# A change to a kernel

A Trainium2 kernel in raw Bass. Each change is traced through the code before it is run; then its result is given, and at the end why.

## The inputs

The reference program's inputs, by name, type and shape:

~~~text
x: float32 [3125, 256]
src: int32 [50000]
dst: int32 [50000]
edge_attr_64: float32 [50000, 64]
L0_gnn_W1: float32 [64, 256]
L0_gnn_b1: float32 [256]
L0_gnn_W2: float32 [256, 256]
L0_gnn_b2: float32 [256]
L0_gnn_U1: float32 [512, 256]
L0_gnn_c1: float32 [256]
L0_gnn_U2: float32 [256, 256]
L0_gnn_c2: float32 [256]
L0_mix_wq: float32 [256, 256]
L0_mix_wk: float32 [256, 256]
L0_mix_wv: float32 [256, 256]
L0_mix_wo: float32 [256, 256]
L0_mix_bo: float32 [256]
L0_mix_ln_k_g: float32 [64]
L0_mix_ln_k_b: float32 [64]
L0_mix_ln_v_g: float32 [64]
L0_mix_ln_v_b: float32 [64]
L0_ffn_gate_w: float32 [256, 16]
L0_ffn_gate_b: float32 [16]
L0_ffn_w1: float32 [16, 256, 512]
L0_ffn_w2: float32 [16, 256, 512]
L0_ffn_w3: float32 [16, 512, 256]
~~~

## The kernel

This version passes the check below. Parts that the changes do not touch are left out, as marked.

~~~python
import concourse.bass as bass
import concourse.mybir as mybir
from contextlib import ExitStack
f32 = mybir.dt.float32
f32r = mybir.dt.float32r
i32 = mybir.dt.int32
ALU = mybir.AluOpType
ACT = mybir.ActivationFunctionType
X = mybir.AxisListType.X
P = 128
N, D, E, RB = 3125, 256, 50000, 64
DC = D // P
NT = -(-N // P)
NP = NT * P
LAST = N - (NT - 1) * P
EG = 512
ET = EG // P
# ... lines 18 to 20 left out
FW = 2 * W
NW = -(-NP // FW)
AW = NW * FW
FAR = 1 << 20
HEADS, HD = 4, 64
NX, HF = 16, 512
HC = HF // P
SB = 256
CHUNKS = ((0, 6), (6, 12), (12, 16), (16, 20), (20, NT))
NB = -(-NT // 2)
# ... lines 31 to 42 stand in the diff
XB = 4
HB = 4
CAPB = (2 * N - NX) // SB + NX
CAPB += CAPB % 2
LOWP = (2 * N - 1) // (2 * SB)
NS = CAPB * SB // P
# ... lines 49 to 53 left out
def ds(start, size):
    return bass.ds(start, size)
# ... lines 56 to 64 left out
def steps(eng, n0, a, b, body):
    if type(n0) is int:
# ... lines 67 to 73 left out
def gps_layer(nc, x_d, src_d, dst_d, first_d, rbf_d, W1_d, b1_d, W2_d, b2_d, U1_d, c1_d, U2_d, c2_d,
# ... lines 75 to 77 left out
    acc_d = nc.dram_tensor("out_rows", (NP + SB, D), f32).ap()
    ctx = ExitStack()
    with ctx:
        def sb(name, shape, dt=f32):
            return ctx.enter_context(nc.sbuf_tensor(name, shape, dt))
        def sem(name):
            return ctx.enter_context(nc.semaphore(name))
        ident = sb("ident", [P, P])
        ones = sb("ones", [P, P])
        before = sb("before", [P, P])
        iota = sb("iota", [P, FW])
        spare = sb("spare", [P, NS])
        valid = sb("valid", [P, 1])
        tok = sb("tok", [P, NT, 2])
# ... lines 92 to 95 left out
        U1 = sb("U1", [P, 2 * DC, D])
# ... lines 97 to 100 left out
        wkv = sb("wkv", [P, DC, 2 * D])
# ... lines 102 to 107 left out
        xnT = sb("xnT", [P, DC, NP])
        st6 = sb("st6", [P, NT, 6])
        mv = sb("mv", [P, NT, 2])
        rstd = sb("rstd", [P, NT])
        v_a = sb("v_a", [P, NT * 8])
# ... lines 113 to 118 left out
        big = sb("big", [P, NT * 2 * D])
        def part(mem, at, *shape):
            size = 1
            for n in shape:
                size *= n
            ap = mem[:, at:at + size]
            if len(shape) == 3:
                return ap.rearrange("p (a b c) -> p a b c", a=shape[0], b=shape[1])
            return ap if len(shape) == 1 else ap.rearrange("p (a b) -> p a b", a=shape[0])
        kvc = part(big, 0, NT, 2 * D)
        agg = part(big, 0, DC, AW)
        EV = DC * AW
        th = [part(big, EV + ET * D * i, ET, D) for i in range(2)]
        hgx = sb("hgx", [P, 2 * ET * D])
        r_v, r_u, r_w = (part(hgx, 1536 + 64 * i, 48) for i in range(3))
        xn = [sb(f"xn{i}", [P, D])[:, :] for i in range(2)] + [part(hgx, 512 + D * i, D) for i in range(2)]
# ... lines 135 to 149 left out
        hids = [[part(fr, 8192 + HC * SB * (2 * i + k), HC, SB) for k in range(2)] for i in range(2)]
# ... lines 151 to 161 left out
        h1f = sb("h1f", [P, DC, EG])
        oh = [sb(f"oh{i}", [P, ET, FW]) for i in range(2)]
        idx = [sb(f"idx{i}", [P, ET], i32) for i in range(2)]
        sq = [h1f[:, i, :] for i in range(2)]
# ... lines 166 to 169 left out
        hflat = h1f[:, :, :].rearrange("p c e -> p (c e)")
        MX = EV + ET * D * 5
        kvt = part(big, MX, DC, P)
        kv_t = part(big, MX + 256, P)
        kv_r = part(big, MX + 384, P)
        A1 = part(big, MX + 512, DC, D)
        kv_s = v_b[:, 0:1]
        sst = [part(hflat, 512 * i, DC, 2 * P) for i in range(2)]
        lg = part(big, EV, NT, NX)
        ohk = part(big, EV + 400, NT, 2, NX)
        t_b = part(big, EV + 1200, NT, 2, NX)
        me, cu = ([part(big, EV + 2000 + 448 * k + NX * (a + r), NX, b - a + 1)
                   for r, (a, b) in enumerate(zip(RCUT, RCUT[1:]))] for k in range(2))
        mask = [part(big, EV + 2896 + 112 * min(r, 1) * 1, NX, b - a + 1)
                for r, (a, b) in enumerate(((0, 6), (12, NT)))]
        t_a = part(big, EV + 3232, 8, NX)
        tcmp = part(big, EV + 3360, CAPB, NX)
        top = part(big, EV + 4000, 2, NT)
        c_e = part(big, EV + 4064, NX)
        cend = part(big, EV + 4080, NX)
        off = part(big, EV + 4096, NX)
        texp_f = part(big, EV + 4112, CAPB)
        rank = part(big, EV + 4160, NT, 2).bitcast(i32)
        slo = part(big, EV + 4224, NT, 2).bitcast(i32)
# ... lines 194 to 201 stand in the diff
        wts = part(hgx, 64, NT, 2)
        exw = part(hgx, 128 + 3 * NS, NT)
        tab = part(hgx, 128, NS).bitcast(i32)
        dest = part(hgx, 128 + NS, NS).bitcast(i32)
        wslot = part(hgx, 128 + 2 * NS, NS)
        tf = [part(big, EV + 128 * i, NS) for i in range(2)]
        upto = wq[:, 0, 0:P]
# ... lines 209 to 215 stand in the diff
        ps = ctx.enter_context(nc.psum_tensor("ps", [P, 8, 512], f32))
        s_par = sem("params_in")
        s_wkv = sem("wkv_in")
# ... lines 219 to 263 left out
        s_gnn = sem("aggregate_done")
# ... lines 265 to 269 left out
        s_ux = sem("xn_parts_done")
# ... lines 271 to 274 left out
        s_uo = sem("u2_done")
        s_x1 = sem("x1_made")
        s_xn2 = sem("xn2_made")
        s_xn2st = [sem(f"xn2_stored{i}") for i in range(XN2B)]
        s_tp2 = sem("xn2_transposed")
# ... lines 280 to 283 left out
        s_cnt = sem("choices_counted")
        s_dif = sem("logit_gap_made")
        s_ex = sem("gap_exp_done")
        s_eq = sem("slot_onehots_made")
        s_hot = sem("slot_tokens_made")
        s_hotw = sem("slot_weights_made")
# ... lines 290 to 296 stand in the diff
        s_wh = [sem(f"w_high{r}") for r in range(3)]
        s_wlo = [sem(f"w_low{r}") for r in range(3)]
        s_sidx = sem("slot_indices_staged")
        s_xs = [sem(f"slot_rows_in{i}") for i in range(2)]
# ... lines 301 to 317 left out
        def _(sp):
            def row(ap, n, parts=P):
                return ap.rearrange("(a n) -> a n", a=1).to_broadcast([parts, n])
# ... lines 321 to 325 left out
            sp.dma_start(basei[:, :], first_d.to_broadcast([P, NG])).then_inc(s_edge, 16)
            sp.dma_start(srcs[:, :], src_d).then_inc(s_src, 16)
            params = [
                (W1[0:RB, :], W1_d), (W1[RB:P, :], W1_d), (W2[:, :, :], W2_d.rearrange("(c p) n -> p c n", p=P)),
                (b1[:, :], b1_d), (b2bc[:, 0, :], row(b2_d, D)), (b2bc[:, 1, :], row(b2_d, D)),
                (U1[:, :, :], U1_d.rearrange("(c p) n -> p c n", p=P)),
                (U2[:, :, :], U2_d.rearrange("(c p) n -> p c n", p=P)),
                (kgb[:, 0, 0:HD], row(kg_d, HD)), (kgb[:, 0, HD:P], row(kg_d, HD)),
                (kgb[:, 1, 0:HD], row(kb_d, HD)), (kgb[:, 1, HD:P], row(kb_d, HD)),
# ... lines 335 to 343 left out
            for t in range(NT):
                sp.wait_ge(s_xn, t + 1)
                sp.dma_start(xn_d[t * P:(t + 1) * P, :], xn[t % XB]).then_inc(s_xnst[t % XB], 16)
                for dst, src in params[2 * t:2 * t + 2]:
                    sp.dma_start(dst, src).then_inc(s_par, 16)
            def edges(n0, h0):
                def load(i, j, p):
                    sp.wait_ge(s_rlo, n0 + i + 1)
                    sp.dma_start(rbf[p][:, :], rbf_d[ds(i, 1), :, :].rearrange("a r e -> (a r) e")).then_inc(s_rbf[p], 16)
# ... lines 353 to 359 left out
            def store_xn2(t):
                sp.wait_ge(s_xn2, t + 1)
                sp.dma_start(xn2_d[t * P:(t + 1) * P, :], xn[t % XN2B]).then_inc(s_xn2st[t % XN2B], 16)
# ... lines 363 to 391 left out
            end = last_pair(sp, lastp)
# ... lines 393 to 396 left out
            for p in range(2):
                sp.wait_ge(s_yst[p], 32 * end + 32)
# ... lines 399 to 401 left out
        def _(pool):
            made = [0]
            def link(ins):
                made[0] += 1
                ins.then_inc(s_pc, 1)
                pool.wait_ge(s_pc, made[0])
# ... lines 408 to 431 left out
            def add_biases(t):
                pool.wait_ge(s_xn, t + 1)
                pool.tensor_tensor(x[:, t, :], x[:, t, :], cb[:, 0, :], ALU.add).then_inc(s_xcb, 1)
# ... lines 435 to 459 left out
            def edges_left():
# ... lines 461 to 466 left out
                pool.tensor_tensor(cover, cover, below, ALU.mult).then_inc(s_left, 1)
# ... lines 468 to 493 left out
            def edges(n0):
                for i in range(NG):
                    pool.wait_ge(s_msg, n0 + max(i + 1, HB))
                    if type(n0) is not int:
                        pool.sem_inc(s_turn, 1)
                    for s in range(ET):
                        col = i * ET + s
                        pool.indirect_dma_start(hg[i % HB][:, s, :], None, xn_d[:, :],
                                                bass.IndirectOffsetOnAxis(srcs[:, col:col + 1], 0))\
# ... lines 503 to 512 left out
            low(U1s, U1[:, :, :])
# ... lines 514 to 516 left out
            def node_low(v, q, n=2):
                for k, (halves, src) in enumerate(((xns[q], xnT), (ags[q], agg))):
                    pool.wait_ge(s_nhi, v * 2 + k + 1)
                    last = low([h[:, :, 0:n * P] for h in halves], src[:, :, ds(v * 2 * P, n * P)])
# ... lines 521 to 535 left out
            node_low(NB - 2, 1)
            silu_low(NB - 3, 0)
# ... lines 538 to 575 stand in the diff
                                            ys[p][:, s, :], None, compute_op=ALU.add).then_inc(s_yst[p], 16)
            pool.sem_inc(s_didx, 2)
# ... lines 578 to 580 left out
            end = last_pair(pool, lastp)
            pool.wait_ge(s_acc, 16 * (len(CHUNKS) + 1))
# ... lines 583 to 586 left out
            with pool.Fori(3, CAPB // 2) as j:
                with pool.If(end > j - 1):
# ... lines 589 to 592 left out
            for k in range(2):
                scatter_slots(end * 2 - 2 + 2 * k, end - 1 + k, 0)
                scatter_slots(end * 2 - 1 + 2 * k, end - 1 + k, 1)
        @block.scalar
        def _(act):
            def row(ap, n, parts=P):
                return ap.rearrange("(a n) -> a n", a=1).to_broadcast([parts, n])
            act.dma_start(wkv[:, :, :], wkvT_d.rearrange("(c p) n -> p c n", p=P)).then_inc(s_wkv, 16)
            act.dma_start(cb[:, 0, :], row(c2_d, D)).then_inc(s_cb, 16)
            act.dma_start(cb[:, 1, :], row(bo_d, D)).then_inc(s_cb, 16)
# ... lines 603 to 607 left out
            def drain_kv(t):
# ... lines 609 to 611 left out
                act.activation(sq[t % 2], ps[:, 2 + t % 2, :], ACT.Square, scale=1.0 / 8).then_inc(s_kvd, 1)
# ... lines 613 to 625 left out
            def edges(n0, h0):
# ... lines 627 to 630 left out
                def silu(i, p):
                    act.wait_ge(s_hlo, n0 + i + 1)
                    for m in range(DC):
                        act.wait_ge(s_w1, (n0 + i) * 2 + 5 + m)
                        act.activation(h1f[:, m, :], ps[:, m, :], ACT.Silu, bias=b1[:, m:m + 1]).then_inc(s_silu, 1)
                    act.wait_ge(s_w2, (n0 + i) * 2 + 2)
                    act.wait_ge(s_silu, (n0 + i) * 2 + 6)
                    act.copy(h1s[p][0], h1f[:, :, :]).then_inc(s_hhi, 1)
                def tanh(i, p):
                    act.wait_ge(s_zb, (n0 + i) * 2 + 6)
                    act.activation(th[p], th[p], ACT.Tanh, scale=0.5).then_inc(s_th, 1)
# ... lines 642 to 669 left out
            def node_high(v, q, n=2, parts=(0, 1)):
                act.wait_ge(s_ux, v + 1)
                for k in parts:
                    act.copy((xns, ags)[k][q][0][:, :, 0:n * P], (xnT, agg)[k][:, :, ds(v * 2 * P, n * P)])\
                        .then_inc(s_nhi, 1)
            def u1_silu(v, q, n=2):
                act.wait_ge(s_u1, v + 1)
                act.wait_ge(s_slo, v + 1)
                for m in range(DC):
                    last = act.activation(sst[q][:, m, 0:n * P], ps[:, q, m * 2 * P:m * 2 * P + n * P], ACT.Silu,
                                          bias=c1[:, m:m + 1])
                last.then_inc(s_us, 1)
                act.wait_ge(s_us, v + 3)
                act.wait_ge(s_uo, v + 1)
                act.copy(sts[q][0][:, :, 0:n * P], sst[q][:, :, 0:n * P]).then_inc(s_shi, 1)
            def copy_xt2(t, i, bank):
                act.wait_ge(s_tp2, t + 3)
                if i < 2:
                    act.wait_ge(s_lg, NT - 2 if t == NT - 1 else t + 1)
                act.copy(xt2[i], ps[:, bank, 0:D].rearrange("p (c q) -> p c q", c=DC)).then_inc(s_xt2, 1)
# ... lines 690 to 695 stand in the diff
            node_high(0, 0, parts=(0,))
            act.wait_ge(s_gnn, 1)
# ... lines 698 to 701 left out
            for v in range(NB):
                if v + 1 < NB:
                    u1_silu(v + 1, (v + 1) % 2, min(2, NT - 2 * v - 2))
                tiles = range(*XN2AT.get(v - 1, (0, 0)))
                late = range(*XN2AT.get(v - 2, (0, 0)))[2:]
# ... lines 707 to 711 left out
                    node_high(v + 3, (v + 3) % 2, min(2, NT - 2 * v - 6))
                for t in tiles[:2]:
# ... lines 714 to 721 stand in the diff
            copy_lg(NT - 3, TAILB[2])
            copy_lg(NT - 2, TAILB[3])
# ... lines 724 to 737 stand in the diff
                if not first:
                    act.wait_ge(*((s_h, i * 4 + 4 + 2 * r + 2) if r < 2 else (s_o, i + 2)))
# ... lines 740 to 752 left out
            def copy_y(i, j, p):
                act.wait_ge(s_o, i + 3)
                if not (type(i) is int and i == p):
                    act.wait_ge(s_yst[p], j * 32)
                for s in range(2):
                    last = act.activation(ys[p][:, s, :], ps[:, 4 + p, s * D:(s + 1) * D], ACT.Copy,
                                          scale=wslot[:, ds(i * 2 + s, 1)])
                last.then_inc(s_y, 1)
            def block_steps(i, j, p, jn, last=False):
# ... lines 762 to 766 left out
                w_high(2, i, j, p, first=(type(i) is int and i == 0))
                if not (type(i) is int and i == 0):
# ... lines 769 to 772 left out
                    w_high(1, i + 1, jn, 1 - p)
            w_high(0, 0, 0, 0, True)
# ... lines 775 to 780 stand in the diff
            act.wait_ge(s_texp, 1)
            end = last_pair(act, lastp)
            with act.Fori(2, CAPB // 2 - 1) as j:
                with act.If(end > j):
                    block_steps(j * 2, j, 0, j)
                    block_steps(j * 2 + 1, j, 1, j + 1)
            block_steps(end * 2, end, 0, end)
            block_steps(end * 2 + 1, end, 1, end + 1, last=True)
            copy_y(end * 2 + 1, end, 1)
        @block.vector
        def _(dve):
            made = [0]
            def link(ins):
                made[0] = made[0] + 1
                ins.then_inc(s_dve, 1)
                dve.wait_ge(s_dve, made[0])
            def rsqrt(y, v, a, b):
                link(dve.tensor_scalar(a.bitcast(i32), v.bitcast(i32), 1, None, ALU.arith_shift_right))
                link(dve.tensor_scalar(y.bitcast(i32), a.bitcast(i32), -1.0, MAGIC, ALU.mult, ALU.add))
                for _ in range(3):
                    link(dve.tensor_tensor(a, y, y, ALU.mult))
                    link(dve.scalar_tensor_tensor(b, a, -0.5, v, ALU.mult, ALU.mult))
                    link(dve.scalar_tensor_tensor(y, b, 1.5, y, ALU.add, ALU.mult))
            def layer_stats(t, n):
                q = slice(t, t + n)
                v = v_c[:, 0:n]
                link(dve.tensor_scalar(v, mv[:, q, 1], EPS, None, ALU.add))
                rsqrt(rstd[:, q], v, v_a[:, 0:n], v_b[:, 0:n])
            def stats(t):
                return dve.bn_stats(st6[:, t, :], x[:, t, :])
            def moments(t):
                return dve.bn_aggr(mv[:, t, :], st6[:, t, :])
            def make_xn(t, nb, ready, stored, used):
                if t >= nb:
                    dve.wait_ge(stored[t % nb], t // nb * 16)
                    dve.wait_ge(used, t - nb + 3)
                dve.tensor_scalar(xn[t % nb], x[:, t, :], mv[:, t, 0:1], rstd[:, t:t + 1],
                                  ALU.subtract, ALU.mult).then_inc(ready, 1)
            def sum_sq(t, p):
                dve.wait_ge(s_kvd, t + 3)
                dve.tensor_reduce(ssq[:, t * 8:t * 8 + 8], sq[p].rearrange("p (h d) -> p h d", d=HD), X, ALU.add)\
# ... lines 822 to 832 left out
            def scale_k(t, p):
                dve.wait_ge(s_kvr, t + 1)
                dve.wait_ge(s_khp, t + 1)
                dve.tensor_tensor(khs[p][:, :, 0:P].rearrange("p j (h d) -> p j h d", d=HD),
                                  kvc[:, t, 0:D].rearrange("p (j h d) -> p j h d", j=2, d=HD),
                                  kvr[:, t * 8:t * 8 + 4].rearrange("p (j h) -> p j h", j=2).unsqueeze(3)
                                  .to_broadcast([P, 2, 2, HD]), ALU.mult).then_inc(s_kh, 1)
# ... lines 840 to 868 left out
            for t in range(NT + KLAG):
# ... lines 870 to 887 left out
                if t == 8:
                    dve.wait_ge(s_left, 1)
                    dve.tensor_reduce(left_p[:, :], cover, X, ALU.add).then_inc(s_cov, 1)
# ... lines 891 to 893 left out
                if t == NT + 3:
                    dve.wait_ge(s_whi, 2)
                    dve.tensor_tensor(W1s[1], W1[:, :], W1s[0].bitcast(f32), ALU.subtract)
                    dve.tensor_tensor(W2s[1], W2[:, :, :], W2s[0].bitcast(f32), ALU.subtract).then_inc(s_wlow, 1)
# ... lines 898 to 924 left out
            def edges(n0, w0, w_n, base, rel_t, mix=(nothing, nothing, nothing)):
# ... lines 926 to 930 left out
                def h1_low(i, p):
                    dve.wait_ge(s_hhi, n0 + i + 1)
                    dve.tensor_tensor(h1s[p][1], h1f[:, :, :], h1s[p][0].bitcast(f32), ALU.subtract).then_inc(s_hlo, 1)
                def bias(i, p):
                    dve.wait_ge(s_w2, (n0 + i) * 2 + 6)
                    dve.tensor_tensor(th[p].rearrange("p (b s) d -> p b (s d)", b=2), ps[:, 2 + 4 * p:4 + 4 * p, :],
                                      b2bc[:, :, :].rearrange("p s d -> p (s d)").unsqueeze(1)
                                      .to_broadcast([P, 2, 2 * D]), ALU.add).then_inc(s_zb, 2)
# ... lines 939 to 949 left out
                def add_window(i, p):
                    at = base(i)
# ... lines 952 to 954 left out
                    dve.scalar_tensor_tensor(a, ps[:, 4 + p, 0:DC * w_n].rearrange("p (c w) -> p c w", c=DC), 0.5,
                                             a, ALU.mult, ALU.add).then_inc(s_agg, 1)
                def step(i, h, p, before=3, after=3):
                    bias(i, p)
# ... lines 959 to 987 left out
            edges(0, 0, W, lambda i: dve.value_load(basei[0:1, ds(i, 1)], min_val=0, max_val=AW - W), rel,
                  (mix_kv, mix_a1, mix_m))
            left = dve.value_load(flag[0:1, 0:1], min_val=0, max_val=E)
            with dve.If(left > 0):
                with dve.Fori(0, NW) as w:
                    edges((w + 1) * NG, w + 1, FW, lambda i: w * FW, dstf)
                    dve.tensor_scalar(dstf[:, :], dstf[:, :], float(FW), None, ALU.subtract).then_inc(s_cov, 1)
                    dve.wait_ge(s_cov, w + 3)
            link(dve.tensor_copy(v_a[:, 0:1], agg[:, 0, 0:1]))
            dve.sem_inc(s_gnn, 1)
            dve.wait_ge(s_xcb, NT)
            dve.sem_inc(s_x1, 2)
            def x1(v, q, n):
# ... lines 1001 to 1008 stand in the diff
                io = iota[:, 0:NX].unsqueeze(1).to_broadcast(shape)
                dve.wait_ge(s_lgc, b + 2)
                link(dve.tensor_tensor(lg[:, q, :], lg[:, q, :], gb[:, :].unsqueeze(1).to_broadcast(shape), ALU.add))
                eq = t_a[:, 0:n, :]
                for k in range(2):
                    m = top[:, k, q]
                    link(dve.tensor_reduce(m, lg[:, q, :], X, ALU.max))
                    link(dve.tensor_tensor(eq, lg[:, q, :], m.unsqueeze(2).to_broadcast(shape), ALU.is_equal))
                    link(dve.scalar_tensor_tensor(eq, eq, -float(NX), io, ALU.mult, ALU.add))
                    link(dve.tensor_reduce(v_a[:, 0:n], eq, X, ALU.min))
                    link(dve.tensor_tensor(ohk[:, q, k, :], eq, v_a[:, 0:n].unsqueeze(2).to_broadcast(shape),
                                           ALU.is_equal))
                    if k == 0:
                        link(dve.scalar_tensor_tensor(lg[:, q, :], ohk[:, q, 0, :], -3e38, lg[:, q, :],
                                                      ALU.mult, ALU.add))
                if b == NT:
                    link(dve.tensor_scalar(ohk[:, NT - 1, :, :], ohk[:, NT - 1, :, :], valid[:, 0:1], None, ALU.mult))
            def count(r):
                a, b = RCUT[r], RCUT[r + 1]
                link(dve.tensor_tensor(me[r][:, :, 1:].rearrange("p e t -> p t e"), ohk[:, a:b, 0, :], ohk[:, a:b, 1, :],
                                       ALU.add))
                if r == 0:
                    link(dve.memset(me[r][:, :, 0], 0.0))
                else:
                    link(dve.tensor_copy(me[r][:, :, 0], cu[r - 1][:, :, RCUT[r] - RCUT[r - 1]]))
                flat = lambda ap: ap.rearrange("p a b -> p (a b)")
                link(dve.tensor_tensor_scan(flat(cu[r]), flat(mask[r // 2]), flat(me[r]), 0.0, ALU.mult, ALU.add))
                dve.sem_inc(s_m12, 1)
# ... lines 1037 to 1047 stand in the diff
            def low_marks(c):
                a, b = ACUT[c], ACUT[c + 1]
                shape = [P, b - a, P]
                for k in range(2):
                    last = dve.tensor_tensor(tA[k][:, a:b, :], iota[:, 0:P].unsqueeze(1).to_broadcast(shape),
                                             slo[:, a:b, k].unsqueeze(2).to_broadcast(shape), ALU.is_equal)
                last.then_inc(s_lo, 1)
            dve.tensor_scalar(upto, before[:, :], -1.0, None, ALU.add)
            for m in mask:
                link(dve.memset(m, 1.0))
                link(dve.memset(m[:, :, 0], 0.0))
# ... lines 1059 to 1070 stand in the diff
                link(last)
                for t0, end in CHUNKS:
                    if (end - 1) // 2 == v:
                        for t in range(t0, end):
# ... lines 1075 to 1145 stand in the diff
            def w_low(r, i, p):
                dve.wait_ge(s_wh[r], i + 1)
                dve.tensor_tensor(ws[r][1], wst[r][p], ws[r][0].bitcast(f32), ALU.subtract).then_inc(s_wlo[r], 1)
            def slots_low(i, p):
                dve.wait_ge(s_xhi, i + 1)
                dve.tensor_tensor(xTs[p][1], ps[:, 7, :].rearrange("p (c q) -> p c q", c=DC),
                                  xTs[p][0].bitcast(f32), ALU.subtract).then_inc(s_xlo, 1)
            def hidden(i, p, q):
                dve.wait_ge(s_h, i * 4 + 8 + 2 * q + 2)
                dve.wait_ge(s_g, i * 2 + q + 1)
                dve.tensor_tensor(hidf[q], gate[q].rearrange("p (k s) -> p k s", k=2),
                                  ps[:, 2 + q, :].rearrange("p (k s) -> p k s", k=2), ALU.mult).then_inc(s_hid, 1)
            def hidden_low(i, p, q):
                dve.wait_ge(s_hdh, i * 2 + q + 1)
                h = slice(2 * q, 2 * q + 2)
                dve.tensor_tensor(hids[p][1][:, h, :], hidf[q], hids[p][0][:, h, :].bitcast(f32), ALU.subtract)\
                    .then_inc(s_hdl, 1)
            def block_steps(i, p, last=False):
# ... lines 1164 to 1168 left out
                w_low(2, i, p)
                hidden(i, p, 1)
                hidden_low(i, p, 1)
# ... lines 1172 to 1179 stand in the diff
                with dve.If(end > j):
                    block_steps(j * 2, 0)
                    block_steps(j * 2 + 1, 1)
            block_steps(end * 2, 0)
            block_steps(end * 2 + 1, 1, last=True)
# ... lines 1185 to 1190 stand in the diff
            def transpose_xn(t, p, bank, ready, made, copied=None, buf=None):
                pe.wait_ge(made, t + 1)
                if copied is not None:
                    pe.wait_ge(*copied)
                of = xn[p if buf is None else buf]
# ... lines 1196 to 1198 left out
            def project(t):
                pe.wait_ge(s_xt, t + 1)
                pe.wait_ge(s_kvd, t + 1)
                for c in range(DC):
                    last = mm(ps[:, 2 + t % 2, :], xnT[:, c, t * P:(t + 1) * P], wkv[:, c, :],
# ... lines 1204 to 1206 left out
            def sum_kv(t, p, start=False, stop=False):
                pe.wait_ge(s_kh, t + 1)
                pe.wait_ge(s_vh, t + 1)
                for c in range(DC):
                    mm(ps[:, 4 + c, 0:P + 1], vhs[p][:, c * P:(c + 1) * P], khs[p][:, c, 0:P + 1], start=start, stop=stop)
                mm(ps[:, 6, 0:D].rearrange("p (c d) -> p c d", c=DC), ones[:, :], khs[p][:, :, 0:P],
# ... lines 1213 to 1216 left out
            for t in range(NT):
# ... lines 1218 to 1222 left out
                if t == 14:
                    pe.wait_ge(s_cov, 1)
                    mm(ps[:, 7, 0:1], ones[:, :], left_p[:, :], start=True, stop=True).then_inc(s_cov, 1)
# ... lines 1226 to 1246 left out
            def edges(n0, h0, w_n, mix=(nothing, nothing)):
# ... lines 1248 to 1254 left out
                def gates(i, p):
                    pe.wait_ge(s_hlo, n0 + i + 2)
                    for s in range(ET):
                        if s % 2 == 0:
                            pe.wait_ge(s_zb, (n0 + i) * 2 + s // 2 + 1)
                        for c in range(DC):
                            for a, b in PARTS:
                                last = mm(ps[:, 2 + 4 * p + s // 2, (s % 2) * D:(s % 2 + 1) * D],
# ... lines 1263 to 1266 left out
                def scatter(i, p):
                    pe.wait_ge(s_msg, n0 + i + HB + 1)
                    pe.wait_ge(s_agg, n0 + i + 1)
                    for c in range(DC):
                        for s in range(ET):
                            last = mm(ps[:, 4 + p, c * w_n:(c + 1) * w_n], msg[p][:, s, c * P:(c + 1) * P],
# ... lines 1273 to 1296 left out
            edges(0, 0, W, (mix_a1, mix_m))
            pe.wait_ge(s_flag, 1)
            left = pe.value_load(flag[0:1, 0:1], min_val=0, max_val=E)
# ... lines 1300 to 1308 stand in the diff
                pe.wait_ge(s_us, v + 1)
                for m in range(DC):
                    for k in range(2 * DC):
                        for a, b in PARTS:
                            last = mm(ps[:, q, m * 2 * P:(m + 1) * 2 * P], U1s[a][:, k, m * P:(m + 1) * P],
                                      (xns if k < DC else ags)[q][b][:, k % DC, :],
# ... lines 1315 to 1321 stand in the diff
                        for a, b in PARTS:
                            last = mm(ps[:, 2 + 2 * q + h, 0:D], xns[q][a][:, k, h * P:(h + 1) * P],
                                      UMs[b][:, DC + k, :], start=k == 0 and (a, b) == PARTS[0], stop=False)
                last.then_inc(s_ux, 1)
            def node_silu(v, q, n=2):
                pe.wait_ge(s_slo, v + 3)
                for h in range(n):
                    for k in range(DC):
                        for a, b in PARTS:
                            last = mm(ps[:, 2 + 2 * q + h, 0:D], sts[q][a][:, k, h * P:(h + 1) * P],
                                      UMs[b][:, k, :], start=False, stop=k == DC - 1 and (a, b) == PARTS[-1])
                return last
            pe.sem_inc(s_tp2, 2)
            pe.sem_inc(s_lg, 2)
            def transpose_xn2(t, bank, free):
                transpose_xn(t, 0, bank, s_tp2, s_xn2, (s_lgc, free), t % XN2B)
            def gate_logits(t, i, bank):
                pe.wait_ge(s_xt2, t + 1)
                for c in range(DC):
                    last = mm(ps[:, bank, D:D + NX], xt2[i][:, c, :], gw[:, c, :], start=c == 0, stop=c == DC - 1)
                last.then_inc(s_lg, 1)
            def count(r):
                n = RCUT[r + 1] - RCUT[r]
                pe.wait_ge(s_m12, r + 1)
                to = ps[:, RBANK[r], D:D + NX * n].rearrange("p (e t) -> p e t", e=NX)
                mm(to, upto, me[r][:, :, 1:], start=True, stop=False)
                return mm(to, ones[:, :], cu[r][:, :, 1:], start=False, stop=True)
            node_xn(0, 0)
            for v in range(NB):
                tiles = range(*XN2AT.get(v - 1, (0, 0)))
                late = range(*XN2AT.get(v - 2, (0, 0)))[2:]
                if v + 1 < NB:
                    node_xn(v + 1, (v + 1) % 2, min(2, NT - 2 * v - 2))
# ... lines 1355 to 1362 stand in the diff
                        gate_logits(t, t % 2, 6 + t % 2)
                    for t in tiles[:2]:
                        transpose_xn2(t, 6 + t % 2, t + 1)
                for t in tiles[:2]:
# ... lines 1367 to 1372 stand in the diff
            gate_logits(NT - 4, 1, TAILB[1])
            transpose_xn2(NT - 1, TAILB[0], NT - 2)
            gate_logits(NT - 3, 2, TAILB[2])
            gate_logits(NT - 2, 3, TAILB[3])
            gate_logits(NT - 1, 0, TAILB[0])
            count(2)
# ... lines 1379 to 1398 stand in the diff
                for s in range(2):
                    for c in range(DC):
                        last = pe.transpose(ps[:, 7, c * SB + s * P:c * SB + (s + 1) * P],
                                            xs[p][:, s, c * P:(c + 1) * P], ident[:, :])
                last.then_inc(s_xsp, 1)
            def expert_up(i, p, q):
# ... lines 1405 to 1407 left out
                for m in range(2):
                    for k in range(2):
                        for c in range(DC):
                            for a, b in PARTS:
                                last = mm(ps[:, 2 * m + q, k * SB:(k + 1) * SB],
# ... lines 1413 to 1415 left out
            def expert_down(i, p):
# ... lines 1417 to 1419 left out
                for s in range(2):
                    for k in range(HC):
                        for a, b in PARTS:
                            last = mm(ps[:, 4 + p, s * D:(s + 1) * D], hids[p][a][:, k, s * P:(s + 1) * P],
                                      ws[2][b][:, k, :],
# ... lines 1425 to 1430 stand in the diff
            pe.wait_ge(s_texp, 1)
            end = last_pair(pe, lastp)
            with pe.Fori(0, CAPB // 2 - 1) as j:
                with pe.If(end > j):
# ... lines 1435 to 1442 left out
            expert_up(end * 2 + 1, 1, 0)
            expert_down(end * 2, 0)
            expert_up(end * 2 + 1, 1, 1)
            expert_down(end * 2 + 1, 1)
def kernel(x, src, dst, edge_attr_64, L0_gnn_W1, L0_gnn_b1, L0_gnn_W2, L0_gnn_b2, L0_gnn_U1, L0_gnn_c1,
# ... lines 1448 to 1457 left out
    arrays = {
# ... lines 1459 to 1464 left out
        "U1": L0_gnn_U1, "c1": np.asarray(L0_gnn_c1).reshape(DC, P).T, "U2": L0_gnn_U2, "c2": L0_gnn_c2,
# ... lines 1466 to 1473 left out
    args = [nc.dram_tensor(k, v.shape, mybir.dt.from_np(v.dtype), kind="ExternalInput").ap()
# ... lines 1475 to 1479 left out
~~~

## The check

Each version is built for the chip and then run in the instruction-level simulator with its race detector on. The run must end, and the outputs must be finite and agree with the reference within bounds. A version can fail by a data race, a semaphore race, a deadlock, NaN or inf, wrong values, a read of memory that it has not written, or a refusal by the build. The simulator fills memory that was never written with NaN and refuses most reads of bytes that still belong to an earlier tile. The race detector takes semaphore waits and drains, with what follows from them, as order. Queue order serves between TensorE's matmuls and transposes, except in the row-tile case below; on another engine it does not order a compute instruction's write after an earlier compute instruction's read, whatever the distance. It also counts as data races, when nothing orders them, two engines on one PSUM bank and 32-partition quadrant, reads included; two matmuls from different row tiles of one tiling mode into one bank and quadrant; and two Pool instructions in which different Q7 cores both read or both write the same 16 partitions, the cores being counted from each operand's start partition. A wait on an engine's compute instruction covers its earlier compute instructions. Most reads of SBUF or PSUM bytes last written under another tensor's name are refused, padding included.

## Change 1, to the kernel above

~~~diff
--- before.py
+++ after.py
@@ -31,12 +31,12 @@
 XN2AT = {3: (0, 2), 4: (2, 4), 5: (4, 6), 6: (6, 8), 7: (8, 10), 8: (10, 12), 9: (12, 14), 10: (14, 18), 11: (18, 20)}
 RCUT = (0, 6, 12, NT)
 XN2B = 4
-TB = 3
+TB = 5
 TAILB = (6, 7, 0, 1)
-RBANK = (2, 4, 4)
+RBANK = (4, 3, 4)
 TCUT = tuple(range(0, NT, TB)) + (NT,)
 NTC = len(TCUT) - 1
-ACUT = (0, 6, 12, 15, 18, 21, NT)
+ACUT = (0, 6, 12, 15, 20, NT)
 XCUT = (0, 2, 8, 16, NT - 1)
 KLAG = 9
 KVCUT = (0, 6, 12, 18, 22, NT)
@@ -194,8 +194,9 @@
         shi = part(big, EV + 4288, NT, 2).bitcast(i32)
         hsel = part(big, EV + 4352, NT, 2)
         hif = part(big, EV + 4416, NT, 2)
-        tE = [part(big, EV + 4480 + 800 * i, 2 * TB, NS) for i in range(2)]
-        tB = [part(m[:, :, :].rearrange("p a b -> p (a b)"), 0, 2 * TB, 2 * NS) for m in (U1, h1f, wkv)]
+        nmr = part(big, EV + 4480, NT)
+        slf = part(big, EV + 4544, NT, 2)
+        tB = [part(m[:, :, :].rearrange("p a b -> p (a b)"), 0, 2 * TB, NS) for m in (U1, h1f, wkv)]
         c_i = sb("c_i", [P, NX], i32)
         texp = sb("texp", [P, CAPB], i32)
         lastp = sb("lastp", [P, 1], i32)
@@ -209,7 +210,7 @@
         wst = [[part(big, 1024 * (2 * r + i), 4, D) for i in range(2)] for r in range(3)]
         xfl = xnT[:, :, :].rearrange("p c n -> p (c n)")
         tA = [xnT[:, k, :].rearrange("p (t l) -> p t l", l=P) for k in range(2)]
-        xs = [part(xfl, 512 * i, 2, D) for i in range(2)]
+        xs = [part(hgx, 1024 + 512 * i, 2, D) for i in range(2)]
         gate = [part(xfl, 1024 + 512 * i, 512) for i in range(2)]
         hidf = [part(xfl, 2048 + 512 * i, 2, SB) for i in range(2)]
         ys = [part(xfl, 3072 + 512 * i, 2, D) for i in range(2)]
@@ -290,7 +291,8 @@
         s_tab = sem("slot_table_done")
         s_rk = sem("ranks_read")
         s_lo = sem("slot_low_marked")
-        s_wts = sem("choice_weights_made")
+        s_rs = sem("xn2_scales_made")
+        s_nx0 = sem("first_xn_low")
         s_tabi = sem("slot_table_kept")
         s_texp = sem("block_experts_ready")
         s_win = [[sem(f"w_in{r}{i}") for i in range(2)] for r in range(3)]
@@ -538,38 +540,29 @@
             node_low(NB - 1, 0, 1)
             silu_low(NB - 2, 1)
             silu_low(NB - 1, 0, 1)
-            def weigh(c):
-                a, b = TCUT[c], TCUT[c + 1]
-                pool.wait_ge(s_eq, c + 1)
-                if c == 0:
-                    pool.wait_ge(s_wts, 1)
-                if c >= 3:
-                    pool.wait_ge(s_tab, c - 2)
-                n = 2 * (b - a)
-                pool.tensor_tensor(tB[c % 3][:, 0:n, NS:2 * NS], tE[c % 2][:, 0:n, :],
-                                   wts[:, a:b, :].rearrange("p t k -> p (t k)").unsqueeze(2)
-                                   .to_broadcast([P, n, NS]), ALU.mult).then_inc(s_hotw, 1)
-            for c in range(NTC):
-                weigh(c)
             for p in range(XN2B):
                 pool.wait_ge(s_xn2st[p], 16 * ((NT + XN2B - 1 - p) // XN2B))
             pool.wait_ge(s_tabi, 1)
             def gather_slots(i, p):
                 pool.wait_ge(s_xsp, i + 1)
-                pool.tensor_copy(idx[p][:, 0:2], tab[:, ds(i * 2, 2)]).then_inc(s_sidx, 1)
-                pool.wait_ge(s_tabi, 1)
-                pool.wait_ge(s_sidx, i + 1)
+                if type(i) is int and i < 4:
+                    at = tab[:, 2 * i:2 * i + 2]
+                    pool.sem_inc(s_sidx, 1)
+                else:
+                    at = idx[p][:, 0:2]
+                    pool.tensor_copy(at, tab[:, ds(i * 2, 2)]).then_inc(s_sidx, 1)
+                    pool.wait_ge(s_tabi, 1)
+                    pool.wait_ge(s_sidx, i + 1)
                 for s in range(2):
                     pool.indirect_dma_start(xs[p][:, s, :], None, xn2_d[:, :],
-                                            bass.IndirectOffsetOnAxis(idx[p][:, s:s + 1], 0))\
-                        .then_inc(s_xs[p], 16)
+                                            bass.IndirectOffsetOnAxis(at[:, s:s + 1], 0)).then_inc(s_xs[p], 16)
             def scatter_slots(i, jp, p):
                 pool.wait_ge(s_y, i + 3)
                 if not (type(i) is int and i == 0):
                     pool.wait_ge(s_yst[1 - p], (jp + p) * 32)
-                pool.wait_ge(s_tabi, 3)
+                pool.wait_ge(s_tabi, 2)
                 pool.tensor_copy(idx[p][:, 2:4], dest[:, ds(i * 2, 2)]).then_inc(s_didx, 1)
-                pool.wait_ge(s_tabi, 3)
+                pool.wait_ge(s_tabi, 2)
                 pool.wait_ge(s_didx, i + 3)
                 for s in range(2):
                     pool.indirect_dma_start(acc_d[:, :], bass.IndirectOffsetOnAxis(idx[p][:, 2 + s:3 + s], 0),
@@ -690,6 +683,12 @@
             def copy_lg(t, bank):
                 act.wait_ge(s_lg, t + 3)
                 act.copy(lg[:, t, :], ps[:, bank, D:D + NX]).then_inc(s_lgc, 1)
+            def xn2(t):
+                act.wait_ge(s_rs, next(k for k in range(len(CHUNKS)) if CHUNKS[k][1] > t) + 1)
+                if t >= XN2B:
+                    act.wait_ge(s_xn2st[t % XN2B], t // XN2B * 16)
+                    act.wait_ge(s_tp2, t - XN2B + 3)
+                act.activation(xn[t % XN2B], x[:, t, :], ACT.Identity, scale=rstd[:, t:t + 1], bias=nmr[:, t:t + 1])                    .then_inc(s_xn2, 1)
             act.sem_inc(s_lgc, 2)
             act.wait_ge(s_w1, 2 * NG + 4)
             act.wait_ge(s_w2, 2 * NG + 4)
@@ -714,8 +713,14 @@
                     copy_lg(t, 6 + t % 2)
                 for t in tiles[2:]:
                     copy_xt2(t, t % 2, 6 + t % 2)
+                for t in range(*XN2AT.get(v, (0, 0))):
+                    xn2(t)
+            for t in range(NT - 5, NT - 1):
+                xn2(t)
             for i in range(4):
                 copy_xt2(NT - 5 + i, i, TAILB[i])
+                if i == 0:
+                    xn2(NT - 1)
             copy_lg(NT - 5, TAILB[0])
             copy_lg(NT - 4, TAILB[1])
             copy_xt2(NT - 1, 0, TAILB[0])
@@ -724,14 +729,6 @@
             copy_lg(NT - 1, TAILB[0])
             act.wait_ge(s_dif, 1)
             act.activation(exw[:, :], exw[:, :], ACT.Exp).then_inc(s_ex, 1)
-            for c in range(NTC):
-                act.wait_ge(s_eq, c + 1)
-                if c >= 3:
-                    act.wait_ge(s_tab, c - 2)
-                for i in range(2 * (TCUT[c + 1] - TCUT[c])):
-                    last = act.activation(tB[c % 3][:, i, 0:NS], tE[c % 2][:, i, :], ACT.Copy,
-                                          scale=tok[:, TCUT[c] + i // 2, i % 2:i % 2 + 1])
-                last.then_inc(s_hot, 1)
             act.sem_inc(s_y, 2)
             def w_high(r, i, j, p, first=False):
                 act.wait_ge(s_win[r][p], (j + 1) * (32 if r < 2 else 16))
@@ -775,6 +772,7 @@
             slots_high(0, 0)
             w_high(1, 0, 0, 0, True)
             block_steps(0, 0, 0, 0)
+            act.wait_ge(s_tabi, 2)
             block_steps(1, 0, 1, 1)
             block_steps(2, 1, 0, 1)
             block_steps(3, 1, 1, 2)
@@ -1001,8 +999,6 @@
                 dve.wait_ge(s_uo, v + 3)
                 xr = x[:, 2 * v:2 * v + n, :]
                 dve.tensor_tensor(xr, ps[:, 2 + 2 * q:2 + 2 * q + n, 0:D], xr, ALU.add).then_inc(s_x1, 1)
-            def xn2(t):
-                make_xn(t, XN2B, s_xn2, s_xn2st, s_tp2)
             def top2(a, b):
                 q, n = slice(a, b), b - a
                 shape = [P, n, NX]
@@ -1037,11 +1033,13 @@
             def ranks(r):
                 a, b = RCUT[r], RCUT[r + 1]
                 n = b - a
+                if r:
+                    dve.wait_ge(s_cnt, r)
                 of = ps[:, RBANK[r], D:D + NX * n].rearrange("p (e t) -> p t e", e=NX)
                 link(dve.tensor_tensor(t_b[:, a:b, :, :], ohk[:, a:b, :, :],
                                        of.unsqueeze(2).to_broadcast([P, n, 2, NX]), ALU.mult))
+                dve.sem_inc(s_rk, 1)
                 link(dve.tensor_reduce(hsel[:, a:b, :], t_b[:, a:b, :, :], X, ALU.add))
-                dve.sem_inc(s_rk, 1)
                 link(dve.tensor_copy(rank[:, a:b, :], hsel[:, a:b, :]))
                 link(dve.tensor_scalar(slo[:, a:b, :], rank[:, a:b, :], P - 1, None, ALU.bitwise_and))
                 link(dve.tensor_scalar(shi[:, a:b, :], rank[:, a:b, :], 7, None, ALU.arith_shift_right))
@@ -1059,12 +1057,6 @@
             for v in range(NB):
                 n = min(2, NT - 2 * v)
                 x1(v, v % 2, n)
-                for t in range(*XN2AT.get(v, (0, 0))):
-                    xn2(t)
-                if v == 8:
-                    ranks(0)
-                if v == 11:
-                    ranks(1)
                 dve.wait_ge(s_x1, v + 3)
                 for k in range(n):
                     last = stats(2 * v + k)
@@ -1075,71 +1067,75 @@
                             last = moments(t)
                         link(last)
                         layer_stats(t0, end - t0)
+                        link(dve.scalar_tensor_tensor(nmr[:, t0:end], mv[:, t0:end, 0], -1.0, rstd[:, t0:end],
+                                                      ALU.mult, ALU.mult))
+                        dve.sem_inc(s_rs, 1)
                 if v == 7:
                     top2(0, 6)
                     count(0)
                 if v == 9:
-                    low_marks(0)
+                    ranks(0)
                 if v == 10:
                     top2(6, 12)
                     count(1)
-            for t in range(*CHUNKS[-1]):
-                xn2(t)
+                if v == 11:
+                    low_marks(0)
+            top2(12, 20)
+            ranks(1)
             low_marks(1)
-            top2(12, 20)
             top2(20, NT)
             count(2)
             link(dve.tensor_tensor(exw[:, :], top[:, 1, :], top[:, 0, :], ALU.subtract))
             dve.sem_inc(s_dif, 1)
-            dve.wait_ge(s_cnt, 1)
+            dve.wait_ge(s_cnt, 2)
             link(dve.tensor_scalar(c_i[:, :], ps[:, RBANK[2], D + 13 * NX:D + 14 * NX], float(SB - 1), None, ALU.add))
             link(dve.tensor_scalar(c_i[:, :], c_i[:, :], SB.bit_length() - 1, None, ALU.arith_shift_right))
             link(dve.tensor_copy(c_e, c_i[:, :]))
             link(dve.tensor_tensor_scan(cend, ones[:, 0:NX], c_e, 0.0, ALU.mult, ALU.add))
+            link(dve.tensor_tensor(off, cend, c_e, ALU.subtract))
+            def places(a, b):
+                n = 2 * (b - a)
+                each = lambda ap: ap[:, a:b, :, :].rearrange("p t k e -> p (t k) e")
+                link(dve.tensor_tensor(each(t_b), each(ohk), off.unsqueeze(1).to_broadcast([P, n, NX]), ALU.mult))
+                link(dve.tensor_reduce(hsel[:, a:b, :], t_b[:, a:b, :, :], X, ALU.add))
+                link(dve.scalar_tensor_tensor(hif[:, a:b, :], hsel[:, a:b, :], float(SB // P), shi[:, a:b, :],
+                                              ALU.mult, ALU.add))
+            def high_marks(c, by):
+                if c >= 3:
+                    dve.wait_ge(s_tab, c - 2)
+                a, b = TCUT[c % NTC], TCUT[c % NTC + 1]
+                for t in range(a, b):
+                    for k in range(2):
+                        last = dve.tensor_scalar(tB[c % 3][:, 2 * (t - a) + k, :], iota[:, 0:NS], hif[:, t, k:k + 1],
+                                                 by[:, t, k:k + 1], ALU.is_equal, ALU.mult)
+                last.then_inc(s_hot, 1)
+            places(0, 12)
+            high_marks(0, tok)
+            high_marks(1, tok)
             ranks(2)
-            link(dve.tensor_tensor(off, cend, c_e, ALU.subtract))
-            each = lambda ap: ap.rearrange("p t k e -> p (t k) e")
-            link(dve.tensor_tensor(each(t_b), each(ohk), off.unsqueeze(1).to_broadcast([P, 2 * NT, NX]), ALU.mult))
-            link(dve.tensor_reduce(hsel, t_b, X, ALU.add))
-            link(dve.scalar_tensor_tensor(hif, hsel, float(SB // P), shi, ALU.mult, ALU.add))
-            def high_marks(c):
-                if c >= 2:
-                    dve.wait_ge(s_hot, c - 1)
-                    dve.wait_ge(s_hotw, c - 1)
-                a, b = TCUT[c], TCUT[c + 1]
-                shape = [P, 2 * (b - a), NS]
-                dve.tensor_tensor(tE[c % 2][:, 0:2 * (b - a), :], iota[:, 0:NS].unsqueeze(1).to_broadcast(shape),
-                                  hif[:, a:b, :].rearrange("p t k -> p (t k)").unsqueeze(2).to_broadcast(shape),
-                                  ALU.is_equal).then_inc(s_eq, 1)
-            high_marks(0)
-            dve.wait_ge(s_ex, 1)
-            link(dve.tensor_scalar(v_a[:, 0:NT], exw[:, :], 1.0, None, ALU.add))
-            link(dve.reciprocal(wts[:, :, 0], v_a[:, 0:NT]))
-            link(dve.tensor_tensor(wts[:, :, 1], wts[:, :, 0], exw[:, :], ALU.mult))
-            link(dve.tensor_scalar(wts[:, NT - 1, :], wts[:, NT - 1, :], valid[:, 0:1], None, ALU.mult))
-            dve.sem_inc(s_wts, 1)
-            high_marks(1)
+            low_marks(2)
+            places(12, NT)
+            high_marks(2, tok)
             link(dve.tensor_tensor(tcmp, cend.unsqueeze(1).to_broadcast([P, CAPB, NX]),
                                    iota[:, 0:CAPB].unsqueeze(2).to_broadcast([P, CAPB, NX]), ALU.is_le))
             link(dve.tensor_reduce(texp_f, tcmp, X, ALU.add))
             link(dve.tensor_scalar(texp[:, :], texp_f, float(NX - 1), None, ALU.min))
             link(dve.tensor_scalar(lastp[:, :], cend[:, NX - 1:NX], -3.0, None, ALU.add))
             dve.tensor_scalar(lastp[:, :], lastp[:, :], 1, None, ALU.arith_shift_right).then_inc(s_texp, 1)
-            for c in range(2, NTC):
-                if 2 <= c - 1 < len(ACUT) - 1:
-                    low_marks(c - 1)
-                high_marks(c)
+            low_marks(3)
+            high_marks(3, tok)
+            low_marks(4)
+            high_marks(4, tok)
+            dve.wait_ge(s_ex, 1)
+            link(dve.tensor_scalar(v_a[:, 0:NT], exw[:, :], 1.0, None, ALU.add))
+            link(dve.reciprocal(wts[:, :, 0], v_a[:, 0:NT]))
+            link(dve.tensor_tensor(wts[:, :, 1], wts[:, :, 0], exw[:, :], ALU.mult))
+            link(dve.tensor_scalar(wts[:, NT - 1, :], wts[:, NT - 1, :], valid[:, 0:1], None, ALU.mult))
             dve.wait_ge(s_tab, NTC)
             held, row = tf
             link(dve.tensor_scalar(held, ps[:, 2, 0:NS], 1.0, None, ALU.is_ge))
             link(dve.tensor_tensor(row, ps[:, 2, 0:NS], held, ALU.subtract))
             link(dve.tensor_copy(tab[:, :], row))
-            dve.sem_inc(s_tabi, 1)
-            link(dve.tensor_copy(wslot[:, :], ps[:, 2, NS:2 * NS]))
-            dve.sem_inc(s_tabi, 1)
-            link(dve.tensor_tensor(row, row, spare[:, :], ALU.subtract))
-            link(dve.tensor_tensor(row, row, held, ALU.mult))
-            link(dve.tensor_tensor(dest[:, :], row, spare[:, :], ALU.add))
             dve.sem_inc(s_tabi, 1)
             dve.sem_inc(s_hid, 2)
             dve.sem_inc(s_xlo, 1)
@@ -1172,8 +1168,16 @@
                 if not last:
                     w_low(1, i + 1, 1 - p)
             w_low(0, 0, 0)
+            for c in range(NTC):
+                high_marks(NTC + c, wts)
             slots_low(0, 0)
             w_low(1, 0, 0)
+            link(dve.tensor_tensor(row, row, spare[:, :], ALU.subtract))
+            link(dve.tensor_tensor(row, row, held, ALU.mult))
+            link(dve.tensor_tensor(dest[:, :], row, spare[:, :], ALU.add))
+            dve.wait_ge(s_tab, 2 * NTC)
+            link(dve.tensor_copy(wslot[:, :], ps[:, 6, 0:NS]))
+            dve.sem_inc(s_tabi, 1)
             dve.wait_ge(s_texp, 1)
             end = last_pair(dve, lastp)
             with dve.Fori(0, CAPB // 2 - 1) as j:
@@ -1185,6 +1189,8 @@
         @block.tensor
         def _(pe):
             mm = pe.matmul
+            pe.sem_inc(s_uo, 2)
+            pe.sem_inc(s_ux, 2)
             pe.wait_ge(s_const, 1)
             pe.sem_inc(s_tp, 2)
             pe.sem_inc(s_kv, 2)
@@ -1300,9 +1306,6 @@
             with pe.If(left > 0):
                 with pe.Fori(0, NW) as w:
                     edges((w + 1) * NG, (w + 1) * (NG // 2), FW)
-            pe.sem_inc(s_uo, 2)
-            pe.sem_inc(s_ux, 2)
-            pe.wait_ge(s_gnn, 1)
             pe.wait_ge(s_ulo, 1)
             def node_xn(v, q, n=2):
                 pe.wait_ge(s_nlo, v + 1)
@@ -1315,7 +1318,7 @@
                                       start=k == 0 and (a, b) == PARTS[0], stop=k == 2 * DC - 1 and (a, b) == PARTS[-1])
                 last.then_inc(s_u1, 1)
                 pe.wait_ge(s_x1, v + 1)
-                if v == 10:
+                if v == 11:
                     pe.wait_ge(s_rk, 1)
                 for h in range(n):
                     for k in range(DC):
@@ -1355,8 +1358,8 @@
                     for t in tiles[:2]:
                         transpose_xn2(t, 6 + t % 2, t + 1)
                 last = node_silu(v, v % 2, min(2, NT - 2 * v))
-                if v in (8, 11):
-                    last = count(0 if v == 8 else 1)
+                if v == 9:
+                    last = count(0)
                 last.then_inc(s_uo, 1)
                 if v + 1 == NB:
                     for t in late:
@@ -1367,6 +1370,7 @@
                     gate_logits(t, t % 2, 6 + t % 2)
                 for t in tiles[2:]:
                     transpose_xn2(t, 6 + t % 2, t + 1)
+            count(1).then_inc(s_cnt, 1)
             for i in range(4):
                 transpose_xn2(NT - 5 + i, TAILB[i], NT - 3)
             gate_logits(NT - 5, 0, TAILB[0])
@@ -1379,20 +1383,21 @@
             mm(ps[:, RBANK[2], D + 13 * NX:D + 14 * NX], ones[:, :], cu[2][:, :, 13], start=True, stop=True)\
                 .then_inc(s_cnt, 1)
             def place(c):
-                pe.wait_ge(s_lo, next(k for k in range(len(ACUT)) if ACUT[k] >= TCUT[c + 1]))
+                if c < NTC:
+                    pe.wait_ge(s_lo, next(k for k in range(len(ACUT)) if ACUT[k] >= TCUT[c + 1]))
                 pe.wait_ge(s_hot, c + 1)
-                pe.wait_ge(s_hotw, c + 1)
-                for i in range(2 * (TCUT[c + 1] - TCUT[c])):
-                    t, k = TCUT[c] + i // 2, i % 2
-                    last = mm(ps[:, 2, 0:2 * NS], tA[k][:, t, :], tB[c % 3][:, i, :],
-                              start=c == 0 and i == 0, stop=t == NT - 1 and k == 1)
+                a, b = TCUT[c % NTC], TCUT[c % NTC + 1]
+                for t in range(a, b):
+                    for k in range(2):
+                        last = mm(ps[:, 2 + 4 * (c // NTC), 0:NS], tA[k][:, t, :], tB[c % 3][:, 2 * (t - a) + k, :],
+                                  start=t == 0 and k == 0, stop=t == NT - 1 and k == 1)
                 last.then_inc(s_tab, 1)
-            for c in range(NTC):
+            for c in range(NTC + 3):
                 place(c)
             pe.sem_inc(s_xsp, 2)
             pe.sem_inc(s_h, 8)
             pe.sem_inc(s_o, 2)
-            pe.wait_ge(s_tabi, 2)
+            pe.wait_ge(s_tabi, 1)
             def turn(i, j, p):
                 pe.wait_ge(s_xs[p], (j + 1) * 32)
                 pe.wait_ge(s_xlo, i + 1)
@@ -1425,6 +1430,8 @@
                                       start=k == 0 and (a, b) == PARTS[0], stop=k == HC - 1 and (a, b) == PARTS[-1])
                 last.then_inc(s_o, 1)
             turn(0, 0, 0)
+            for c in range(NTC + 3, 2 * NTC):
+                place(c)
             expert_up(0, 0, 0)
             turn(1, 0, 1)
             expert_up(0, 0, 1)
~~~

### Trace

1. Hunks in order.
- TB 3→5, RBANK (4,3,4), ACUT shortened.
- tE goes; nmr (EV+4480) and slf appear; tB shrinks to 10 x 80.
- xs moves from xnT to hgx[1024:2048].
- s_wts is replaced by s_rs and s_nx0.
- Pool: weigh goes; gather_slots reads tab directly for i<4; the s_tabi wait 3→2.
- ACT: xn2 moves here; the token-marking loop goes; a wait s_tabi≥2 sits after block 0.
- DVE: ranks/low_marks/places/high_marks are rescheduled; weights get a second pass over tB; dest and wslot come later.
- PE: s_uo/s_ux increments go to the start, the s_gnn wait goes, count(0) sits at v=9, count(1) after the loop, place runs 10 times into banks 2 and 6.

2. Sizes. CAPB = 6234//256+16 = 40, NS = 80. tB needs 800 of the 1024 floats in each of U1, h1f, wkv. In hgx (2048): wts 64–114, tab 128–208, dest 208–288, wslot 288–368, exw 368–393, xn[2..3] 512–1024, xs 1024–2048. These are disjoint. nmr's 25 floats fit before slf at EV+4544. EV is at least 6400, so held and row do not meet wst (0–6144).

3. xn2 on ACT: `act.activation(xn[t % XN2B], x[:, t, :], ACT.Identity, scale=rstd..., bias=nmr...)`. Both pointers are [128,1] fp32; the Trainium skill's ScalarE page gives func(scale*in+bias), so x*rstd − mean*rstd results. nmr is linked before `dve.sem_inc(s_rs, 1)`. s_rs rises at v=2,5,7,9,12. Tile 0 needs 1, tile 6 needs 2, tile 12 needs 3, tile 16 needs 4, tile 20 needs 5. Reuse waits on s_xn2st and s_tp2 keep the old counts. For t<4 the old order came through DVE, and s_rs carries DVE's history.

4. Can ACT block itself? At v=10 it makes 14..17; tile 17 waits s_tp2≥16, the transpose of 13, copied earlier in that same ACT iteration. At v=11, 18 and 19 need transposes 14 and 15, also copied by then. After the loop 20..23 need s_rs 5, from DVE v=12, whose x1 needs node_silu(12), fed by u1_silu(12) in ACT iteration 11. xn2(24) waits s_tp2≥23, transpose 20, just waited for by copy_xt2(20). No cycle.

5. count(0). PE v=9 puts it into bank 4, columns from D, after node_silu(9), then s_uo reaches 12, which is what x1(9) awaits. ranks(0) follows x1(9). Bank 4 is next written by node_xn(11), which has `if v == 11: pe.wait_ge(s_rk, 1)` and s_x1≥12. The early s_rk follows the linked PSUM read, and the following reduce reads SBUF only.

6. count(1). node_xn(12) has n=1 and of banks 2 and 3 uses bank 2 alone; its wait s_x1≥13 covers x1(10), the last reader of bank 3. Bank 4 for count(2) comes after s_m12 3, hence after all x1 reads and ranks(0).

7. Does removing `pe.wait_ge(s_gnn, 1)` free PE too early? node_xn(0) waits s_nlo≥1. node_low's final part needs s_nhi≥2, and ACT makes the agg part after its own s_gnn wait. Banks 2 up also wait for s_x1, initialised by DVE after s_gnn. The increment line of s_nlo is left out.

8. Early s_ux lets `node_high(0, 0, parts=(0,))` write xns[0] sooner. ACT first waits s_w1 and s_w2 at 2*NG+4: silu's last wait is (NG−1)*2+5+1 = 2NG+4, and bias's last is (NG−1)*2+6 = 2NG+4, so all first- and second-layer matmuls of the main edge loop are done. The last scatter matmuls, those of scatter(NG−3) to scatter(NG−1), are not covered by those. What xns lies over is left out, so this stays a residual risk. All other node_high calls printed come after s_gnn.

9. low_marks. ACUT = 0,6,12,15,20,25 gives five calls; place thresholds for TCUT 5,10,15,20,25 are 1,2,3,4,5. low_marks(2) precedes high_marks(2), and (3),(4) precede theirs. The columns overwritten in xnT at v=11 are 0–768, last needed by node pair 2.

10. high_marks. Two pointer scalars, hif and tok/wts, are both fp32, so they share a dtype, as the VectorE page requires. `off` moved up, before both. For tB[1]=h1f, readers of sst end before s_slo, which node_silu and x1 follow. tok was read by ACT before; its writer is left out, though DVE has followed Pool's much later silu_low through s_uo.

11. Ring of three: call 3 waits s_tab 1, 4 waits 2, 5 waits 3, 9 waits 7. PE issues place(0..7) before turn(0), so DVE's call 9 is satisfied by place(6). place(8),(9) wait s_hot 9 and 10, already reachable. DVE's slots_low(0) then meets turn(0) through ACT. w_low(0,0,0) ahead of call 5 needs only ACT's weight split. No deadlock there.

12. Banks: the first pass uses bank 2, read into held and row before s_tabi 1; expert_up follows PE's s_tabi≥1. The second uses bank 6; its last ACT reader, copy_lg(24), is ahead of top2(20,NT)'s s_lgc 27 and so of s_hot. turn(0) touches bank 7, so it does not clear bank 6's accumulation bits. DVE reads bank 6 after s_tab≥10.

13. tA still lives in xnT during place(8),(9). gate, hidf and ys overlay it, but each needs PE results issued after those matmuls. xs would have collided, and it is now in hgx. ACT's copy_y(0) uses wslot in block 1, after `act.wait_ge(s_tabi, 2)`; dest is linked before the same increment, and scatter waits 2.

14. gather_slots: each call adds one to s_sidx in either branch, so wait i+1 from i=4 holds. tab is ready by s_tabi 1. xs reuse waits s_xsp i+1.

15. Weighing: counts, banks and orders close. The riskiest new access is xns[0] under the early s_ux, closed as far as printed by the s_w1/s_w2 waits; next is the second pass in bank 6, closed by `dve.wait_ge(s_tab, 2 * NTC)`. If it fails, a data race on xns[0] is likeliest. The forecast is a pass.

Verdict before the run: it passes the check (chance of passing: 75 in 100).

### Result

The version passed the check.

## Why change 1 passed

A near version failed with a data race:

~~~text
RaceCondition: Single-core race (core 0)
WRITE(xnT) without proper synchronization with prior op READ(xnT) which is PE instruction #4480, but this WRITE is only synchronized with PE instructions through #4479. The current op is SDMA packets on SWDGE queue 0 (qPoolDynamic) engines 0,1,2,3,4,5,6,7,8,9,10,11,12,13,14,15 (#392 on engine 0).
Prior Instruction I-16586 :  PE Matmult wait:S[slot_tokens_made]>=6 out=[dt.float32@ps_set+3072:[[4096, 128], [1, 80]]] in=[dt.float32@wkv_set:[[1024, 128], [1, 80]], dt.float32@xnT_set:[[6400, 128], [1, 128]]] start_tensor_calc=True stop_tensor_calc=False tile_size=(128, 128) tile_position=(0, 0) 
[cut]
~~~

From that version to this one:

~~~diff
--- before.py
+++ after.py
@@ -211,5 +211,5 @@
         xfl = xnT[:, :, :].rearrange("p c n -> p (c n)")
         tA = [xnT[:, k, :].rearrange("p (t l) -> p t l", l=P) for k in range(2)]
-        xs = [part(xfl, 512 * i, 2, D) for i in range(2)]
+        xs = [part(hgx, 1024 + 512 * i, 2, D) for i in range(2)]
         gate = [part(xfl, 1024 + 512 * i, 512) for i in range(2)]
         hidf = [part(xfl, 2048 + 512 * i, 2, SB) for i in range(2)]
~~~

The weak spot is `xs`. `tA` is laid over `xnT`, and the slot tables are now built in two passes: `place(0)` to `place(4)` into bank 2 and `place(5)` to `place(9)` into bank 6. DVE raises `s_tabi` to 1 after `dve.wait_ge(s_tab, NTC)`, so the Pool gathers may start while the second pass still reads `xnT`.

In the near version `xs` lay at the start of `xnT`. Its message names a PE matmul that waits `slot_tokens_made` ≥ 6, with its output at element 3072 (6 × 512, bank 6), reading `wkv` and `xnT`. That is the first matmul of `place(5)`, reading tile 0. The gather was ordered only through #4479, likely the last matmul of `place(4)`.

It also precedes `place(8)` and `place(9)`.

`part(hgx, 1024 + 512 * i, 2, D)` puts the gathered rows at 1024 to 2048 of `hgx`, clear of the slot tables (up to 393) and of `xn[2]`, `xn[3]` (512 to 1024). In the earlier kernel `place` made one pass, so the wait on `s_tab` covered every read of `tA`.

The trace in hindsight. The deciding step is 13: "xs would have collided, and it is now in hgx", with step 2 showing the `hgx` ranges disjoint. It does not say that the collision already begins with `place(5)`, nor that only the `s_tab` wait of 5 orders the first two gathers; step 15 then ranks other accesses as riskiest. Steps 7, 8 and 10 rested partly on left-out lines; the pass settles for the checker the open doubt about `xns` in step 8. On a chip that is not run.

To carry over. When a table is built in a second pass that overlaps later work, check that each buffer laid over the pass's operands is written only after a completion wait that counts the second pass, or move it to other bytes.
